# A change to a kernel

A Trainium2 kernel in Tile. Each change is traced through the code before it is run; then its result is given, and at the end why.

## The inputs

The reference program's inputs, by name, type and shape:

~~~text
L0_attn_x: float32 [8, 512, 256]
L0_attn_w_gate: float32 [256, 4]
L0_attn_w_q: float32 [256, 128]
L0_attn_w_k: float32 [4, 256, 128]
L0_attn_w_v: float32 [4, 256, 256]
L0_attn_w_gk1: float32 [4, 256, 16]
L0_attn_w_gk2: float32 [4, 16, 128]
L0_attn_b_gk: float32 [4, 128]
L0_attn_w_ks: float32 [256, 128]
L0_attn_w_vs: float32 [256, 256]
L0_attn_w_gk1s: float32 [256, 16]
L0_attn_w_gk2s: float32 [16, 128]
L0_attn_b_gks: float32 [128]
L0_attn_w_g: float32 [256, 256]
L0_attn_w_o: float32 [256, 256]
L0_attn_norm_w: float32 [64]
L0_ffn_Ws: float32 [256, 8]
L0_ffn_bs: float32 [8]
L0_ffn_W1: float32 [8, 256, 1024]
L0_ffn_b1: float32 [8, 1024]
L0_ffn_W2: float32 [8, 1024, 256]
L0_ffn_b2: float32 [8, 256]
~~~

## The kernel

This version passes the check below. Parts that the changes do not touch are left out, as marked.

~~~python
from contextlib import ExitStack
import concourse.bass as bass
import concourse.tile as tile
from concourse import mybir
from concourse._compat import with_exitstack
F32 = mybir.dt.float32
I32 = mybir.dt.int32
BF16 = mybir.dt.bfloat16
AF = mybir.ActivationFunctionType
ALU = mybir.AluOpType
AX = mybir.AxisListType
P = 128
B, S, D = 8, 512, 256
NC = S // P
# ... lines 15 to 17 left out
H, HK, HV = 4, 32, 64
DK, DV = H * HK, H * HV
M = 4
# ... lines 21 to 27 left out
CH = 64
# ... lines 29 to 35 left out
E, F = 8, 1024
K = N // E
NJ = K // P
NF = F // P
ROW = D + E
# ... lines 41 to 75 left out
def _constants():
# ... lines 77 to 79 left out
    c = {
# ... lines 81 to 95 left out
        "apart": np.tile((np.arange(S) % CH != 0)[None, :], (P, 1)),
# ... lines 97 to 144 left out
):
    nc = tc.nc
    PSUM = bass.MemoryType.PSUM
    out_rows = out.rearrange("b s d -> (b s) d")
# ... lines 149 to 156 left out
    def aux(name):
        return psum["mm"].tile([P, 512], F32, tag="aux", bufs=2, name=name)
    def acc_bank(name):
        return psum["acc"].tile([P, 512], F32, tag="acc", name=name)
    def two_banks(name):
        return psum["mm"].tile([P, 2, 512], F32, tag="pair", bufs=1, name=name)
# ... lines 163 to 165 left out
    keep = cpool.tile([P, CH], I32, name="keep")
# ... lines 167 to 170 left out
    ident, ones = C("ident"), C("ones")
    mhalf = cpool.tile([P, H * NC], F32, name="mhalf")
    nc.gpsimd.memset(mhalf, -0.5)
    rows = dpool.tile([N, ROW], F32, name="rows")
    rows_v = rows.rearrange("(n p) f -> p n f", p=P)
    prob = cpool.tile([P, 2, E, NT // 2], F32, name="prob")
    nc.scalar.preload_act_table_set("natural_log_exp_and_others")
    def inv_sqrt(pool, sums, scale, n, name):
        v = pool.tile([P, n], F32, tag="isq_v", name=f"isq_v_{name}")
        nc.vector.tensor_scalar(v, sums, scale, EPS, ALU.mult, ALU.add)
        r = pool.tile([P, n], F32, tag="isq_r", name=f"isq_r_{name}")
        nc.gpsimd.tensor_tensor(r, v, mhalf[:, :n], ALU.pow)
        return r
    def moments(pool, src, name):
        n = src.shape[1]
        st = pool.tile([P, n, 6], F32, tag="ln_st", name=f"ln_st_{name}")
        mv = pool.tile([P, n, 2], F32, tag="ln_mv", name=f"ln_mv_{name}")
        for c in range(n):
            nc.vector.bn_stats(st[:, c, :], src[:, c, :])
            nc.vector.bn_aggr(mv[:, c, :], st[:, c, :])
        return mv, inv_sqrt(pool, mv[:, :, 1], 1.0, n, f"ln_{name}")
    def normalised(src, dst, mv, r):
        for c in range(src.shape[1]):
            nc.vector.tensor_scalar(
                dst[:, c, 0:D], src[:, c, :], mv[:, c, 0:1], r[:, c : c + 1], ALU.subtract, ALU.mult
# ... lines 196 to 198 left out
    def transposed(dst, src, name, bank=aux):
        for k in range(2):
            tp = bank(f"tp_{name}_{k}")
            for c in range(NC):
                nc.tensor.transpose(tp[:, c * P : (c + 1) * P], src[:, c, k * P : (k + 1) * P], ident)
            if k == 0:
                nc.vector.tensor_copy(dst[:, k, :], tp)
            else:
                nc.scalar.copy(dst[:, k, :], tp)
    wp = ctx.enter_context(tc.tile_pool(name="wp", bufs=1))
    wg = wp.tile([P, 2, DV + M], F32, name="wg")
# ... lines 210 to 248 left out
    def gate_and_logits(bp, sp, up, b, xnT):
        gate = bp.tile([P, NC, DV], F32, tag="gate", name=f"gate_{b}")
# ... lines 251 to 264 left out
            ls = up.tile([P, NC // 2 * DV], F32, tag="sq", name=f"ls_{b}_{i}")
# ... lines 266 to 273 left out
    def routing(sp, b, lg):
# ... lines 275 to 282 left out
        ahead = sp.tile([P, NC, M, M], F32, tag="ahead", name=f"ahead_{b}")
        tie = sp.tile([P, NC, M, M], F32, tag="tie", name=f"tie_{b}")
# ... lines 285 to 320 left out
    def head_norms(sp, up, b, halves):
        ms = sp.tile([P, NC, H], F32, tag="ms", name=f"ms_{b}")
        for i in range(NC // 2):
            sq = up.tile([P, 2, DV], F32, tag="sq", name=f"sq_{b}_{i}")
# ... lines 325 to 332 left out
    def projected_out(up, b, xt, halves, gate, ri):
        for i in range(NC // 2):
            og = up.tile([P, 2, DV], F32, tag="og", name=f"og_{b}_{i}")
# ... lines 336 to 342 left out
            tp = aux(f"otp_{b}_{i}")
# ... lines 344 to 348 left out
            ot = up.tile([P, 4 * P], F32, tag="ot", name=f"ot_{b}_{i}")
# ... lines 350 to 363 left out
    def expert_inputs(bp, sp, b, xt):
        xr = bp.tile([P, NC, ROW], F32, tag="xn", name=f"xr_{b}")
# ... lines 366 to 368 left out
        rp = aux(f"rp_{b}")
# ... lines 370 to 378 left out
        re = sp.tile([P, NC, E], F32, tag="re", name=f"re_{b}")
# ... lines 380 to 385 left out
        rm = sp.tile([P, NC], F32, tag="rm", name=f"rm_{b}")
        nc.vector.tensor_reduce(rm, re, AX.X, ALU.max)
        nc.vector.tensor_tensor(re, re, rm.unsqueeze(2).to_broadcast([P, NC, E]), ALU.subtract)
        nc.scalar.activation(re, re, AF.Exp)
        nc.vector.tensor_reduce(rm, re, AX.X, ALU.add)
        nc.vector.reciprocal(rm, rm)
        nc.vector.tensor_tensor(xr[:, :, D:], re, rm.unsqueeze(2).to_broadcast([P, NC, E]), ALU.mult)
        lo = b * NC % (NT // 2)
        nc.vector.tensor_copy(prob[:, b * 2 // B, :, lo : lo + NC].rearrange("p e c -> p c e"), xr[:, :, D:])
        nc.sync.dma_start(out=rows_v[:, b * NC : (b + 1) * NC, :], in_=xr)
    def finish(bp, sp, up, b, xt, halves, gate):
        ri = head_norms(sp, up, b, halves)
        projected_out(up, b, xt, halves, gate, ri)
        expert_inputs(bp, sp, b, xt)
    NG = 1 + M // 2
    far = cpool.tile([P, B * NG * NCH], F32, name="far")
    squares = cpool.tile([P, 2 * NS + 1], F32, name="squares")
    def attention_by_chunks():
        with ExitStack() as actx:
            wc = actx.enter_context(tc.tile_pool(name="wc", bufs=1))
# ... lines 406 to 412 stand in the diff
            load(0)
            load_weights()
            at = wc.tile([P, NCH // 2, H, CH], F32, name="at")
            nc.gpsimd.memset(at, 0.0)
            vbuf = [wc.tile([P, NC, 2, DV], F32, name=f"vals{i}") for i in range(2)]
            for t in vbuf:
                for i in range(2):
                    nc.gpsimd.memset(t[(1 - i) * CH : (2 - i) * CH, :, i, :], 0.0)
# ... lines 421 to 428 stand in the diff
            nc.vector.tensor_scalar(row_of, C("token")[:, :NC], 1.0, None, ALU.add)
            wgk = wc.tile([P, 2, NS, DK], F32, name="wgk")
            def low_rank(m):
                tp = bank(f"w1t_{m}")
                for k in range(2):
                    nc.tensor.transpose(tp[:LOW, k * P : (k + 1) * P], wgk1[:, k, m, :], ident)
                w1t = up.tile([LOW, 2 * P], F32, tag="w1t", name=f"w1t_{m}")
                nc.vector.tensor_copy(w1t, tp[:LOW, : 2 * P])
# ... lines 437 to 450 left out
            def turned(dst, src, name, pair=True):
                n = src.shape[1]
                both = two_banks(f"tp_{name}") if pair else None
                for k in range(2):
                    tp = both[:, k, :] if pair else aux(f"tp_{name}_{k}")
                    for c in range(n):
                        nc.tensor.transpose(tp[:, c * P : (c + 1) * P], src[:, c, k * P : (k + 1) * P], ident)
                    if not pair:
                        nc.scalar.copy(dst[:, k, :], tp[:, : n * P])
                if pair:
                    nc.scalar.copy(dst, both[:, :, : n * P])
            def a_moments(b):
                state[b]["of_a"] = moments(sp, state[b]["x"], f"a{b}")
            def a_rows(b):
                q = state[b]
                q["xn"] = bp.tile([P, NC, D], F32, tag="xn", name=f"xn_{b}")
                normalised(q["x"], q["xn"], *q["of_a"])
                q["xrows"] = dpool.tile([1 + S, D], F32, name=f"xrows_{b}")
                nc.sync.dma_start(out=q["xrows"][0:1, :], in_=zero)
                nc.sync.dma_start(out=q["xrows"][1:, :].rearrange("(c p) d -> p c d", p=P), in_=q["xn"])
                q["yrows"] = dpool.tile([1 + M * CAP, DV], F32, name=f"yrows_{b}")
                nc.sync.dma_start(out=q["yrows"][0:1, :], in_=zero)
            def a_turned(b, pair=True):
                q = state[b]
                q["xT"] = bp.tile([P, 2, S], F32, tag="xT", bufs=4, name=f"xnT_{b}")
# ... lines 476 to 482 stand in the diff
                        nc.tensor.matmul(
                            gp[:, : DV + M],
                            lhsT=q["xT"][:, k, c * P : (c + 1) * P],
# ... lines 486 to 489 left out
                    nc.scalar.copy(q["gate"][:, c, :], gp[:, : DV + M])
            def silu_log(b, i):
                q = state[b]
                ls = q["ls", i] = up.tile([P, NC // 2, DV], F32, tag="sq", name=f"ls_{b}_{i}")
                nc.scalar.activation(ls, q["gate"][:, 2 * i : 2 * i + 2, :DV], AF.Abs)
                nc.scalar.activation(ls, ls, AF.Exp, scale=-1.0)
                nc.scalar.activation(ls, ls, AF.Ln, bias=1.0)
            def silu_sum(b, i):
                q = state[b]
                ls = q["ls", i]
                nc.vector.scalar_tensor_tensor(ls, q["gate"][:, 2 * i : 2 * i + 2, :DV], 0.0, ls, ALU.min, ALU.subtract)
            def silu_exp(b, i):
                nc.scalar.activation(state[b]["ls", i], state[b]["ls", i], AF.Exp)
            def silu(b, i):
                q = state[b]
                gf = q["gate"][:, 2 * i : 2 * i + 2, :DV]
                nc.vector.tensor_tensor(gf, gf, q["ls", i], ALU.mult)
            def chosen(b):
                q = state[b]
                lg_in = q["gate"][:, :, DV:]
                mx = sp.tile([P, NC], F32, tag="mx", name=f"mx_{b}")
                nc.vector.tensor_reduce(mx, lg_in, AX.X, ALU.max)
                lg = sp.tile([P, NC, M], F32, tag="lg", name=f"lg_{b}")
                nc.vector.tensor_tensor(lg, lg_in, mx.unsqueeze(2).to_broadcast([P, NC, M]), ALU.subtract)
                nc.vector.tensor_scalar(lg, lg, LN_TINY, None, ALU.max)
                q["ex"] = sp.tile([P, NC, M], F32, tag="ex", name=f"ex_{b}")
# ... lines 516 to 523 stand in the diff
                nc.vector.tensor_tensor(
                    tie.rearrange("p c m j -> p c (m j)"), tie.rearrange("p c m j -> p c (m j)"), lower, ALU.mult
                )
                nc.vector.tensor_tensor(ahead, ahead, tie, ALU.add)
                sel = q["sel"] = sp.tile([P, NC, M], F32, tag="sel", name=f"sel_{b}")
                nc.vector.tensor_reduce(sel, ahead, AX.X, ALU.add)
# ... lines 530 to 534 left out
            def counted(b):
                q = state[b]
# ... lines 537 to 616 left out
            def kept_tokens(b, *pairs):
                q = state[b]
                for n in pairs:
                    if n % 2 == 0:
                        q["xc", n // 2] = bp.tile([P, NC, D], F32, tag="xc", name=f"xc_{b}_{n // 2}")
                    src = bp.tile([P, 2], I32, tag="src", bufs=4, name=f"src_{b}_{n}")
# ... lines 623 to 625 left out
            def output_places(b):
                q = state[b]
# ... lines 628 to 631 left out
                nc.vector.tensor_reduce(tot, rw, AX.X, ALU.add)
                nc.vector.reciprocal(tot, tot)
                nc.vector.tensor_tensor(rw, rw, tot.unsqueeze(2).to_broadcast([P, NC, M]), ALU.mult)
                nc.vector.tensor_tensor(rw, rw, kept, ALU.mult)
                at_row = sp.tile([P, NC, M], F32, tag="at_row", name=f"at_row_{b}")
                nc.vector.tensor_tensor(
                    at_row, kept, C("first_row").unsqueeze(1).to_broadcast([P, NC, M]), ALU.mult
                )
                nc.vector.tensor_tensor(at_row, at_row, minus, ALU.subtract)
                two = sp.tile([P, 2, NC], F32, tag="two", bufs=3, name=f"two_{b}")
                nc.vector.tensor_reduce(two[:, 0, :], at_row, AX.X, ALU.max)
                nc.vector.tensor_reduce(two[:, 1, :], at_row, AX.X, ALU.add)
                nc.vector.tensor_tensor(two[:, 1, :], two[:, 1, :], two[:, 0, :], ALU.subtract)
                q["two"] = two
                wts = q["wts"] = bp.tile([P, 2, NC], F32, tag="wts", name=f"wts_{b}")
                nc.vector.tensor_tensor(
                    at_row, at_row, two[:, 0, :].unsqueeze(2).to_broadcast([P, NC, M]), ALU.is_equal
                )
                nc.vector.tensor_tensor(at_row, at_row, rw, ALU.mult)
                nc.vector.tensor_reduce(wts[:, 0, :], at_row, AX.X, ALU.add)
                nc.vector.tensor_reduce(wts[:, 1, :], rw, AX.X, ALU.add)
                nc.vector.tensor_tensor(wts[:, 1, :], wts[:, 1, :], wts[:, 0, :], ALU.subtract)
            def outputs_of(b, *tiles):
                q = state[b]
                for c in tiles:
                    y = q["y", c] = bp.tile([P, 2, DV], F32, tag="y", bufs=NC, name=f"y_{b}_{c}")
                    dst = bp.tile([P, 2], I32, tag="dst", bufs=4, name=f"dst_{b}_{c}")
                    nc.vector.tensor_copy(dst, q["two"][:, :, c])
                    for i in range(2):
                        gathered(y[:, i, :], q["yrows"], dst[:, i : i + 1])
            HALVES = range(NC // 2)
            def combined(b, halves=HALVES):
                q = state[b]
                for j in halves:
                    for c in (2 * j, 2 * j + 1):
                        o = q["o"][:, c, :]
                        for i in range(2):
                            nc.vector.scalar_tensor_tensor(
                                o, q["y", c][:, i, :], q["wts"][:, i, c : c + 1], o, ALU.mult, ALU.add
                            )
# ... lines 672 to 677 stand in the diff
                    ms = sp.tile([P, 2 * H], F32, tag="ms", name=f"ms_{b}_{j}")
                    nc.vector.tensor_reduce(ms, q["sq", j].rearrange("p c (h v) -> p (c h) v", h=H), AX.X, ALU.add)
                    q["ri", j] = inv_sqrt(sp, ms, 1.0 / HV, 2 * H, f"o{b}_{j}")
            def o_gated(b, halves=HALVES):
                q = state[b]
                for j in halves:
                    og = q["og", j] = up.tile([P, 2, DV], F32, tag="og", name=f"og_{b}_{j}")
                    nc.vector.tensor_tensor(
                        og.rearrange("p c (h v) -> p (c h) v", h=H),
                        q["o"][:, 2 * j : 2 * j + 2, :].rearrange("p c (h v) -> p (c h) v", h=H),
                        q["ri", j].unsqueeze(2).to_broadcast([P, 2 * H, HV]),
                        ALU.mult,
                    )
# ... lines 691 to 706 stand in the diff
                    yp = q["yp", j] = aux(f"yp_{b}_{j}")
                    for i in range(2):
                        for k in range(2):
                            n = 2 * i + k
                            nc.tensor.matmul(
                                yp[:, i * D : (i + 1) * D],
                                lhsT=q["ot"][:, j, n * P : (n + 1) * P],
# ... lines 714 to 717 left out
            def residual(b, halves=HALVES):
                q = state[b]
# ... lines 720 to 722 left out
                cs = slice(2 * halves[0], 2 * halves[-1] + 2)
                nc.sync.dma_start(out=out[b].rearrange("(c p) d -> p c d", p=P)[:, cs, :], in_=q["x"][:, cs, :])
            def f_moments(b, halves=HALVES):
                for j in halves:
                    state[b]["of_f", j] = moments(sp, state[b]["x"][:, 2 * j : 2 * j + 2, :], f"f{b}_{j}")
            def f_rows(b, halves=HALVES):
                q = state[b]
                if halves[0] == 0:
                    q["xr"] = bp.tile([P, NC, ROW], F32, tag="xn", name=f"xr_{b}")
                for j in halves:
                    cs = slice(2 * j, 2 * j + 2)
                    normalised(q["x"][:, cs, :], q["xr"][:, cs, :], *q["of_f", j])
            def f_turned(b, halves=HALVES):
                q = state[b]
                if halves[0] == 0:
                    q["xrT"] = bp.tile([P, 2, S], F32, tag="xrT", bufs=1, name=f"xrT_{b}")
                cs = slice(2 * halves[0], 2 * halves[-1] + 2)
# ... lines 740 to 746 stand in the diff
                            rp[:, c * E : (c + 1) * E],
                            lhsT=q["xrT"][:, k, c * P : (c + 1) * P],
                            rhs=wsel[:, k, :],
                            start=(k == 0),
                            stop=(k == 1),
                        )
# ... lines 753 to 773 stand in the diff
                lo = b * NC % (NT // 2) + c0
                nc.vector.tensor_copy(prob[:, b * 2 // B, :, lo : lo + n].rearrange("p e c -> p c e"), xr[:, :, D:])
                nc.sync.dma_start(out=rows_v[:, b * NC + c0 : b * NC + c0 + n, :], in_=xr)
# ... lines 777 to 791 stand in the diff
                    for m, ts in [(M, slice(0, S))] if same else self.mems:
                        for k in range(2):
                            nc.tensor.matmul(
                                pp[:, ts], lhsT=w(k, m), rhs=self.xT[:, k, ts], start=(k == 0), stop=(k == 1)
                            )
                    return pp
                def tokens(self):
                    u = self.u
                    if self.gi == 0:
                        return
                    self.xT = bp.tile([P, 2, S], F32, tag="xT", bufs=4, name=f"xcT_{u}")
                    turned(self.xT, state[self.b]["xc", self.gi - 1], f"c{u}", False)
                def gates(self):
                    u = self.u
                    if self.gi == 0:
                        self.xT = state[self.b]["xT"]
                    zp = self.projected(lambda k, m: wgk[:, k, m, :], "zp", False)
                    self.az = az = up.tile([P, S], F32, tag="az", bufs=1, name=f"az_{u}")
                    self.rz = rz = up.tile([P, S], F32, tag="rz", bufs=1, name=f"rz_{u}")
# ... lines 811 to 816 left out
                def values(self):
                    self.vals = vbuf[self.i % 2]
                    for i in range(NC // 2):
# ... lines 820 to 831 left out
                        for j in range(2):
                            js = slice(j * CH, (j + 1) * CH)
                            nc.scalar.copy(
                                self.vals[js, 2 * i : 2 * i + 2, j, :], vp[js, :].rearrange("p (c f) -> p c f", c=2)
                            )
                def decays(self):
                    u, b, gi = self.u, self.b, self.gi
                    gs, rz = self.az, self.rz
                    nc.vector.tensor_tensor(rz, rz, gs, ALU.add)
                    nc.vector.tensor_tensor_scan(gs, C("apart"), rz, 0.0, ALU.mult, ALU.add)
                    g3 = gs.rearrange("p (c t) -> p c t", t=CH)
                    mid = up.tile([P, NCH], F32, tag="mid", name=f"mid_{u}")
                    nc.vector.tensor_copy(mid, g3[:, :, CH // 2 - 1])
                    nc.vector.tensor_tensor(g3, g3, mid.unsqueeze(2).to_broadcast([P, NCH, CH]), ALU.subtract)
                    self.ka = up.tile([P, S], F32, tag="ka", bufs=1, name=f"ka_{u}")
                    nc.scalar.activation(self.ka, gs, AF.Exp, scale=1.0 / GATE_NORM)
                    self.qa = up.tile([P, S], F32, tag="qa", name=f"qa_{u}")
                    nc.scalar.activation(self.qa, gs, AF.Exp, scale=-1.0 / GATE_NORM)
                    lo = (b * NG + gi) * NCH
                    nc.vector.tensor_tensor(far[:, lo : lo + NCH], mid, g3[:, :, CH - 1], ALU.max)
                    self.wm = wms[gi]
                    step = up.tile([P, NCH], F32, tag="step", name=f"step_{u}")
                    nc.vector.tensor_tensor(step[:, : NCH - 1], g3[:, : NCH - 1, CH - 1], mid[:, 1:], ALU.add)
                    r = len(self.runs)
                    used = NCH // r - 1
                    nc.scalar.activation(
                        self.wm.rearrange("p v (r c) -> p v r c", r=r)[:, :, :, :used],
                        step.rearrange("p (r c) -> p r c", r=r)[:, :, :used].unsqueeze(1).to_broadcast([P, HV, r, used]),
# ... lines 860 to 867 left out
                def heads_apart(self):
                    self.qh = qh = up.tile([P, 2, S], F32, tag="qh", name=f"qh_{self.u}")
                    for i in range(2):
                        nc.scalar.activation(qh[:, i, :], self.qa, AF.Copy, scale=C("odd")[:, i : i + 1])
                def scores(self):
                    u, ka = self.u, self.ka
                    pair = two_banks(f"sc_{u}")
                    sc = [pair[:, g, :].rearrange("p (n h t) -> p n h t", h=2, t=CH) for g in range(2)]
                    half = CH // 2
                    for c in range(NCH):
                        i, p = c % 2, c // 2
                        for r in range(2):
                            lo = c * CH + r * half
                            js = slice(i * CH + r * half, i * CH + (r + 1) * half)
# ... lines 882 to 895 left out
                def turned_keys(self):
                    tp = bank(f"ktp_{self.u}")
# ... lines 898 to 901 left out
                def direct(self):
                    self.op = [acc_bank(f"op_{self.u}_{g}").rearrange("p (n f) -> p n f", f=P) for g in range(2)]
                    for i in range(2):
                        for c in range(NCH):
                            p, js = c // 2, slice(c % 2 * CH, (c % 2 + 1) * CH)
                            for g in range(2):
                                h = 2 * g + i
                                nc.tensor.matmul(
# ... lines 910 to 914 left out
                                    skip_group_check=True,
                                )
                def states(self):
# ... lines 918 to 920 left out
                    for p in range(NC):
                        for h in range(H):
                            hs = slice(h * HK, (h + 1) * HK)
                            nc.tensor.matmul(
                                kvs[hs, 2 * p : 2 * p + 2, :],
                                lhsT=kn[:, p * P + h * HK : p * P + (h + 1) * HK],
                                rhs=vals[:, p, :, h * HV : (h + 1) * HV],
# ... lines 928 to 930 left out
                    us = up.tile([P, HV, NCH], F32, tag="us", bufs=1, name=f"us_{u}")
                    nc.vector.tensor_tensor_scan(
                        us.rearrange("p v c -> p (v c)"),
                        kv,
                        self.wm.rearrange("p v c -> p (v c)"),
# ... lines 936 to 939 left out
                    self.st = up.tile([P, NCH, 2, HV], F32, tag="st", bufs=1, name=f"st_{u}")
                    for i in range(2):
                        nc.scalar.activation(
                            self.st[:, :, i, :], us.rearrange("p v c -> p c v"), AF.Copy, scale=C("odd")[:, i : i + 1]
# ... lines 944 to 949 stand in the diff
                            nc.tensor.matmul(
                                self.op[g][self.half(g, c), c // 2, :],
                                lhsT=self.qa[hs, c * CH : (c + 1) * CH],
                                rhs=self.st[hs, c - 1].rearrange("p i v -> p (i v)"),
                                start=False,
# ... lines 955 to 960 stand in the diff
                        nc.vector.tensor_copy(og[i * CH : (i + 1) * CH, :, P:], self.op[1][self.half(1, i)])
                    if gi == 0:
                        state[b]["o"] = og
                        return
                    nc.sync.dma_start(
                        out=state[b]["yrows"][1 + (gi - 1) * S : 1 + gi * S, :].rearrange("(n p) f -> p n f", p=P), in_=og
                    )
            def weight_square(n):
                w = wq if n == 2 * NS else (wk, wv)[n % 2][:, :, n // 2, :]
                size = 2 * (DV if n % 2 and n < 2 * NS else DK)
# ... lines 971 to 977 stand in the diff
            def put(i, slot, rank, fn, *args):
                slots.setdefault((i, slot), []).append((rank, fn, args))
# ... lines 980 to 995 stand in the diff
                put(i - 2, "A", 1, counted, b)
                put(i - 2, "V", 0, placed, b)
                put(i - 2, "D", 0, who_product, b)
                put(i - 2, "S", 0, own_rows, b)
                put(i - 2, "Y", 0, spread_product, b)
                put(i - 2, "W", 1, kept_rows, b)
                put(i - 2, "W", 1, kept_tokens, b, 0)
                put(i - 2, "W", 6, kept_tokens, b, 1)
                put(i - 1, "V", 3, kept_tokens, b, 2)
# ... lines 1005 to 1033 stand in the diff
                if i > 0:
                    if n:
                        n.gates()
                    run(i, "A")
# ... lines 1038 to 1040 left out
                    run(i, "V")
                g.scores()
                g.turned_keys()
                if i > 0:
                    run(i, "B")
                    if n:
                        n.decays()
                    run(i, "X")
                g.direct()
                run(i, "D")
                g.states()
                run(i, "S")
# ... lines 1053 to 1093 left out
            a_moments(1)
            a_rows(1)
            output_places(0)
            b1p = bank("b1p")
            nc.tensor.transpose(b1p[:, : E * NF], b1r, ident[: E * NF, : E * NF])
            nc.vector.tensor_copy(b1s, b1p[:, : E * NF])
            for i in range(2):
                silu_log(0, i)
                silu_sum(0, i)
                silu_exp(0, i)
                silu(0, i)
            in_turn(groups[0])
# ... lines 1106 to 1119 stand in the diff
            bp = actx.enter_context(tc.tile_pool(name="bpb", bufs=2))
            sp = actx.enter_context(tc.tile_pool(name="spb", bufs=2))
            up = actx.enter_context(tc.tile_pool(name="upb", bufs=1))
            xp = actx.enter_context(tc.tile_pool(name="xpb", bufs=3))
            xs = {0: load_x(xp, 0)}
# ... lines 1125 to 1130 left out
            more = wb_.tile([P, P + DV], F32, name="more")
# ... lines 1132 to 1136 left out
            at = [wb_.tile([P, H, P], F32, name=f"atb{i}") for i in range(n_at)]
            qbd = [wb_.tile([P, H, S], F32, name=f"qbd{i}") for i in range(n_q)]
# ... lines 1139 to 1144 left out
            for b in range(B):
# ... lines 1146 to 1152 left out
                gate, lg = gate_and_logits(bp, sp, up, b, xnT)
# ... lines 1154 to 1190 left out
                for m in range(NS):
# ... lines 1192 to 1269 left out
                    tp = bank(f"ktp_{u}")
# ... lines 1271 to 1274 left out
                    state = [None]
# ... lines 1276 to 1286 left out
                    for c in range(NC):
                        cs = slice(c * P, (c + 1) * P)
# ... lines 1289 to 1292 left out
                        for l, size in enumerate(BLOCKS):
                            n, half = P // size, size // 2
# ... lines 1295 to 1304 left out
                        for l, size in enumerate(BLOCKS):
                            n, half = P // size, size // 2
# ... lines 1307 to 1332 left out
                        for h in range(H):
                            nc.tensor.matmul(
# ... lines 1335 to 1339 left out
                                skip_group_check=True,
                            )
                        if c > 0:
                            nc.tensor.matmul(
# ... lines 1344 to 1348 left out
                                skip_group_check=True,
                            )
                finish(bp, sp, up, b, xt, op, gate)
    def experts(way, beside=None):
        with ExitStack() as ectx:
            tk = ectx.enter_context(tc.tile_pool(name=f"tk{way}", bufs=1))
# ... lines 1355 to 1379 left out
            nc.vector.tensor_copy(same, C("same"))
# ... lines 1381 to 1430 left out
            one = ones[:, 0:1].to_broadcast([P, 2 * P])
# ... lines 1432 to 1482 left out
            idx = tk.tile([P, E * NJ], I32, name=f"idx{way}")
# ... lines 1484 to 1486 left out
            def find_tokens(e):
# ... lines 1488 to 1503 left out
                nc.vector.tensor_scalar(num[:, :, 1, :], oa, C("token")[:, 0:1], None, ALU.mult)
                who = found[e] = bank(f"who_{e}{way}")
                for n in range(NT):
                    j = n % 4
                    nc.tensor.matmul(
# ... lines 1509 to 1513 left out
                        skip_group_check=True,
                    )
            def found_tokens(e):
# ... lines 1517 to 1527 left out
                part = fp.tile([P, 2, NJ], F32, tag="part", name=f"part_{e}{way}")
                nc.vector.tensor_reduce(part, pick.rearrange("p k (u i) -> p k i u", u=4), AX.X, ALU.add)
                nc.vector.scalar_tensor_tensor(
                    idx[:, e * NJ : (e + 1) * NJ], part[:, 0, :], float(P), part[:, 1, :], ALU.mult, ALU.add
                )
            def gather(e, behind=None):
                xg = fp.tile([P, NJ, ROW], F32, tag="xg", name=f"xg_{e}{way}")
                for j in range(NJ):
                    i = e * NJ + j
                    ins = nc.gpsimd.indirect_dma_start(
                        out=xg[:, j, :],
                        out_offset=None,
                        in_=rows,
                        in_offset=bass.IndirectOffsetOnAxis(ap=idx[:, i : i + 1], axis=0),
                    ).ins
# ... lines 1543 to 1548 stand in the diff
                for k in range(2):
                    tp = bank(f"tp_e{e}_{k}{way}")
                    for j in range(NJ):
                        nc.tensor.transpose(
                            tp[:, j * P : (j + 1) * P], xgs[e][:, j, k * P : (k + 1) * P], ident
                        )
                    ins = (nc.vector.tensor_copy if k == 0 else nc.scalar.copy)(xgTs[e][:, k, :], tp).ins
                return ins
            digits(slice(0, 1))
# ... lines 1558 to 1560 left out
            digits(slice(1, E))
# ... lines 1562 to 1564 left out
            for e in range(E):
                if e + 2 < E:
# ... lines 1567 to 1581 left out
                if e + 2 < E:
                    find_tokens(e + 2)
                for j in range(NJ):
                    if j == 1 and e + 2 < E:
                        found_tokens(e + 2)
                    if j == 2 and e + 1 < E:
                        turned_tokens(e + 1)
                    yp = aux(f"eyp_{e}_{j}{way}")
                    for f in range(NF):
                        nc.tensor.matmul(
                            yp[:, :D],
                            lhsT=hT[:, f, j * P : (j + 1) * P],
                            rhs=w2[:, f, :],
                            start=(f == 0),
                            stop=(f == NF - 1),
                        )
# ... lines 1598 to 1611 stand in the diff
        nc.vector.tensor_reduce(bad[:, 0:1], far, AX.X, ALU.max)
        nc.vector.tensor_scalar(bad[:, 0:1], bad[:, 0:1], REACH * GATE_NORM, None, ALU.is_gt)
        nc.vector.tensor_reduce(bad[:, 1:2], squares, AX.X, ALU.add)
        n_bad = bank("n_bad")
# ... lines 1616 to 1618 left out
    with ExitStack() as pctx:
        psum_pools(pctx, "", 2)
        attention_by_chunks()
        experts("", first_way_failed)
    n = nc.values_load(bad_i[0:1, 0:1], min_val=0, max_val=P + 1)
    with tc.If(n > 0), ExitStack() as pctx:
        psum_pools(pctx, "_2", 4)
        attention_by_blocks()
        experts("_2")
# ... lines 1628 to 1673 left out
~~~

## The check

Each version is built for the chip and then run in the instruction-level simulator with its race detector on. The run must end, and the outputs must be finite and agree with the reference within bounds. A version can fail by a data race, a semaphore race, a deadlock, NaN or inf, wrong values, a read of memory that it has not written, or a refusal by the build. The simulator fills memory that was never written with NaN and refuses most reads of bytes that still belong to an earlier tile. Tile gives a tile its slot at its first write; tiles of one tag take their slots in the order in which the code first writes them, while other ready work may be reordered; a deadlock over slots is found when the kernel is built.

## Change 1, to the kernel above

~~~diff
--- before.py
+++ after.py
@@ -406,7 +406,7 @@
             bp = actx.enter_context(tc.tile_pool(name="bp", bufs=2))
             sp = actx.enter_context(tc.tile_pool(name="sp", bufs=2))
             up = actx.enter_context(tc.tile_pool(name="up", bufs=2))
-            xp = actx.enter_context(tc.tile_pool(name="xp", bufs=4))
+            xp = actx.enter_context(tc.tile_pool(name="xp", bufs=5))
             state = [{} for _ in range(B)]
             def load(b):
                 state[b]["x"] = load_x(xp, b)
@@ -421,8 +421,7 @@
             wms = [wc.tile([P, HV, NCH], F32, name=f"wm{i}") for i in range(NG)]
             for t in wms:
                 nc.gpsimd.memset(t, 0.0)
-            zero = wc.tile([1, D], F32, name="zero")
-            nc.gpsimd.memset(zero, 0.0)
+            zero = vbuf[0][CH : CH + 1, 0, 0, :]
             nbgk = wc.tile([P, NS], F32, name="nbgk")
             nc.vector.tensor_scalar(nbgk, bgk, -1.0, None, ALU.mult)
             row_of = wc.tile([P, NC], F32, name="row_of")
@@ -476,7 +475,7 @@
                 turned(q["xT"], q["xn"], f"a{b}", pair)
             def gate_products(b):
                 q = state[b]
-                q["gate"] = bp.tile([P, NC, DV + M], F32, tag="gate", bufs=3, name=f"gate_{b}")
+                q["gate"] = bp.tile([P, NC, DV + M], F32, tag="gate", bufs=4, name=f"gate_{b}")
                 for c in range(NC):
                     gp = aux(f"gp_{b}_{c}")
                     for k in range(2):
@@ -516,8 +515,8 @@
                 nc.scalar.activation(q["ex"], lg, AF.Exp)
                 other = lg.unsqueeze(2).to_broadcast([P, NC, M, M])
                 own = lg.unsqueeze(3).to_broadcast([P, NC, M, M])
-                ahead = sp.tile([P, NC, M, M], F32, tag="ahead", name=f"ahead_{b}")
-                tie = sp.tile([P, NC, M, M], F32, tag="tie", name=f"tie_{b}")
+                ahead = sp.tile([P, NC, M, M], F32, tag="ahead", bufs=1, name=f"ahead_{b}")
+                tie = sp.tile([P, NC, M, M], F32, tag="tie", bufs=1, name=f"tie_{b}")
                 nc.vector.tensor_tensor(ahead, other, own, ALU.is_gt)
                 nc.vector.tensor_tensor(tie, other, own, ALU.is_equal)
                 lower = C("lower").unsqueeze(1).to_broadcast([P, NC, M * M])
@@ -672,6 +671,34 @@
                     sq = q["sq", j] = up.tile([P, 2, DV], F32, tag="sq", name=f"sq_{b}_{j}")
                     half = q["o"][:, 2 * j : 2 * j + 2, :]
                     nc.gpsimd.tensor_tensor(sq, half, half, ALU.mult)
+            def y_sums(b, *tiles):
+                q = state[b]
+                if tiles[0] == 0:
+                    q["ysum"] = bp.tile([P, NC, DV], F32, tag="o_s", name=f"ysum_{b}")
+                for c in tiles:
+                    y = q["y", c]
+                    nc.vector.tensor_scalar(y[:, 0, :], y[:, 0, :], q["wts"][:, 0, c : c + 1], None, ALU.mult)
+                    nc.vector.scalar_tensor_tensor(
+                        q["ysum"][:, c, :], y[:, 1, :], q["wts"][:, 1, c : c + 1], y[:, 0, :], ALU.mult, ALU.add
+                    )
+            def squares_and_gates(b, halves=HALVES):
+                q = state[b]
+                for j in halves:
+                    cs = slice(2 * j, 2 * j + 2)
+                    q["sq", j] = up.tile([P, 2, DV], F32, tag="sq", name=f"sq_{b}_{j}")
+                    q["og", j] = up.tile([P, 2, DV], F32, tag="og", name=f"og_{b}_{j}")
+                    for g in range(2):
+                        fs = slice(g * P, (g + 1) * P)
+                        half = q["op"][g][:, cs, :]
+                        nc.scalar.activation(q["sq", j][:, :, fs], half, AF.Square)
+                        nc.vector.tensor_tensor(q["og", j][:, :, fs], half, q["gate"][:, cs, fs], ALU.mult)
+            def o_scaled(b, halves=HALVES):
+                q = state[b]
+                for j in halves:
+                    og = q["og", j].rearrange("p c (h v) -> p (c h) v", h=H)
+                    nc.vector.tensor_tensor(
+                        og, og, q["ri", j].unsqueeze(2).to_broadcast([P, 2 * H, HV]), ALU.mult
+                    )
             def o_norms(b, halves=HALVES):
                 q = state[b]
                 for j in halves:
@@ -691,16 +718,20 @@
                     nc.vector.tensor_tensor(og, og, q["gate"][:, 2 * j : 2 * j + 2, :DV], ALU.mult)
             def o_turned(b, halves=HALVES):
                 q = state[b]
-                both = two_banks(f"otp_{b}_{halves[0]}")
+                apart = b >= B - 2
                 if halves[0] == 0:
                     q["ot"] = up.tile([P, 2, 4 * P], F32, tag="ot", bufs=1, name=f"ot_{b}")
+                both = None if apart else two_banks(f"otp_{b}")
                 for j in halves:
+                    tp = aux(f"otp_{b}_{j}") if apart else both[:, j, :]
                     for n in range(4):
                         nc.tensor.transpose(
-                            both[:, j, n * P : (n + 1) * P], q["og", j][:, n // 2, n % 2 * P : (n % 2 + 1) * P], ident
+                            tp[:, n * P : (n + 1) * P], q["og", j][:, n // 2, n % 2 * P : (n % 2 + 1) * P], ident
                         )
-                js = slice(halves[0], halves[-1] + 1)
-                nc.scalar.copy(q["ot"][:, js, :], both[:, js, :])
+                    if apart:
+                        nc.scalar.copy(q["ot"][:, j, :], tp)
+                if not apart:
+                    nc.scalar.copy(q["ot"], both)
             def o_projected(b, halves=HALVES):
                 q = state[b]
                 for j in halves:
@@ -740,7 +771,7 @@
                 turned(q["xrT"][:, :, cs.start * P : cs.stop * P], q["xr"][:, cs, :], f"f{b}_{halves[0]}")
             def f_logits(b, halves=HALVES):
                 q = state[b]
-                rp = q["rp"] = aux(f"rp_{b}_{halves[0]}")
+                rp = q["rp", halves[0]] = aux(f"rp_{b}_{halves[0]}")
                 for c in range(2 * halves[0], 2 * halves[-1] + 2):
                     for k in range(2):
                         nc.tensor.matmul(
@@ -753,21 +784,21 @@
             def f_exps(b, halves=HALVES):
                 q = state[b]
                 c0, n = 2 * halves[0], 2 * len(halves)
-                re = q["re"] = sp.tile([P, n, E], F32, tag="re", name=f"re_{b}_{c0}")
+                re = q["re", halves[0]] = sp.tile([P, n, E], F32, tag="re", name=f"re_{b}_{c0}")
                 nc.vector.tensor_tensor(
                     re,
-                    q["rp"][:, c0 * E : (c0 + n) * E].rearrange("p (c e) -> p c e", c=n),
+                    q["rp", halves[0]][:, c0 * E : (c0 + n) * E].rearrange("p (c e) -> p c e", c=n),
                     bsel.unsqueeze(1).to_broadcast([P, n, E]),
                     ALU.add,
                 )
-                rm = q["rm"] = sp.tile([P, n], F32, tag="rm", name=f"rm_{b}_{c0}")
+                rm = q["rm", halves[0]] = sp.tile([P, n], F32, tag="rm", name=f"rm_{b}_{c0}")
                 nc.vector.tensor_reduce(rm, re, AX.X, ALU.max)
                 nc.vector.tensor_tensor(re, re, rm.unsqueeze(2).to_broadcast([P, n, E]), ALU.subtract)
                 nc.scalar.activation(re, re, AF.Exp)
             def f_shares(b, halves=HALVES):
                 q = state[b]
                 c0, n = 2 * halves[0], 2 * len(halves)
-                re, rm, xr = q["re"], q["rm"], q["xr"][:, c0 : c0 + n, :]
+                re, rm, xr = q["re", halves[0]], q["rm", halves[0]], q["xr"][:, c0 : c0 + n, :]
                 nc.vector.tensor_reduce(rm, re, AX.X, ALU.add)
                 nc.vector.reciprocal(rm, rm)
                 nc.vector.tensor_tensor(xr[:, :, D:], re, rm.unsqueeze(2).to_broadcast([P, n, E]), ALU.mult)
@@ -777,15 +808,15 @@
             class Group:
                 def __init__(self, i, b, gi):
                     self.i, self.b, self.gi = i, b, gi
+                    self.sums = gi == 0 and b >= B - 2
                     self.u = f"{b}_{gi}"
                     if gi == 0:
                         self.mems, self.runs = [(M, slice(0, S))], [range(NCH)]
                     else:
                         self.mems = [(2 * gi - 2 + i, slice(i * CAP, (i + 1) * CAP)) for i in range(2)]
                         self.runs = [range(i * NCH // 2, (i + 1) * NCH // 2) for i in range(2)]
-                @staticmethod
-                def half(g, c):
-                    i = c % 2 if g == 0 else 1 - c % 2
+                def half(self, g, c):
+                    i = c % 2 if g == 0 or self.sums else 1 - c % 2
                     return slice(i * CH, (i + 1) * CH)
                 def projected(self, w, name, same):
                     pp = bank(f"{name}_{self.u}")
@@ -944,6 +975,16 @@
                         )
                 def carried(self):
                     u, b, gi = self.u, self.b, self.gi
+                    if self.sums:
+                        for g in range(2):
+                            nc.tensor.matmul(
+                                self.op[g],
+                                lhsT=ident,
+                                rhs=state[b]["ysum"][:, :, g * P : (g + 1) * P],
+                                start=False,
+                                stop=False,
+                                skip_group_check=True,
+                            )
                     for c in (c for run in self.runs for c in run[1:]):
                         for g in range(2):
                             hs = slice(g * P // 2, (g + 1) * P // 2)
@@ -955,6 +996,9 @@
                                 stop=True,
                                 skip_group_check=True,
                             )
+                    if self.sums:
+                        state[b]["op"] = self.op
+                        return
                     og = bp.tile([P, NC, DV], F32, tag="o_s" if gi == 0 else "o_m", name=f"o_{u}")
                     nc.scalar.copy(og[:, :, :P], self.op[0])
                     for i in range(2):
@@ -971,7 +1015,8 @@
                 sq = up.tile([P, 2 * DV], F32, tag="og", name=f"wsq_{n}")
                 sqv = sq[:, :size].rearrange("p (k f) -> p k f", k=2)
                 nc.scalar.activation(sqv, w, AF.Square, accum_out=squares[:, n : n + 1])
-            kinds = [(b, gi) for b in range(B - 1) for gi in range(NG)] + [(B - 1, gi) for gi in (1, 2, 0)]
+            kinds = [(b, gi) for b in range(B - 2) for gi in range(NG)]
+            kinds += [(b, gi) for b in (B - 2, B - 1) for gi in (1, 2)] + [(B - 2, 0), (B - 1, 0)]
             groups = [Group(i, *kind) for i, kind in enumerate(kinds)]
             n_groups = len(groups)
             slots = {}
@@ -980,16 +1025,18 @@
             def run(i, slot):
                 for _, fn, args in sorted(slots.pop((i, slot), []), key=lambda w: w[0]):
                     fn(*args)
+            def at_group(b, gi):
+                return kinds.index((b, gi))
             for g in groups[2:]:
                 put(g.i - 2, "B", 0, g.tokens)
             for n in range(2 * NS + 1):
                 put(n + 1, "X", 9, weight_square, n)
             for b in range(1, B):
-                i = NG * b - (b == B - 1)
+                i = at_group(b, 1) - 1
                 if b > 1:
-                    put(NG * b - 6, "W", 1, load, b)
-                    put(NG * b - 5, "W", 4, a_moments, b)
-                    put(NG * b - 5, "W", 9, a_rows, b)
+                    put(i - 6, "W", 1, load, b)
+                    put(i - 5, "W", 4, a_moments, b)
+                    put(i - 5, "W", 9, a_rows, b)
                 put(i - 3, "A", 0, a_turned, b, b < B - 1)
                 put(i - 3, "B", 1, gate_products, b)
                 put(i - 3, "W", 2, chosen, b)
@@ -1005,29 +1052,45 @@
                 put(i - 1, "W", 0, kept_tokens, b, 3)
                 put(i - 2, "W", 5, output_places, b)
                 for n in range(2):
-                    put(NG * b - 2, "X", 2, silu_log, b, n)
-                    put(NG * b - 2, "W", 7, silu_sum, b, n)
-                    put(NG * b - 1, "X", 2, silu_exp, b, n)
-                    put(NG * b - 1, "W", 1, silu, b, n)
-            for b in range(B - 1):
-                i = NG * b + 2
+                    put(i - 2, "X", 2, silu_log, b, n)
+                    put(i - 2, "W", 7, silu_sum, b, n)
+                    put(i - 1, "X", 2, silu_exp, b, n)
+                    put(i - 1, "W", 1, silu, b, n)
+            for b in range(B):
+                i = at_group(b, 2)
                 put(i, "W", 8, outputs_of, b, 0)
                 put(i + 1, "V", 3, outputs_of, b, 1)
                 put(i + 1, "X", 0, outputs_of, b, 2)
                 put(i + 1, "Y", 1, outputs_of, b, 3)
-                put(i + 1, "W", 4, combined, b)
-                put(i + 2, "V", 1, o_norms, b)
-                put(i + 2, "W", 2, o_gated, b)
-                put(i + 3, "A", 1, o_turned, b)
-                put(i + 3, "B", 2, o_projected, b)
-                put(i + 3, "W", 2, residual, b)
-                put(i + 3, "W", 3, f_moments, b)
-                put(i + 4, "W", 0, f_rows, b)
-                put(i + 5, "A", 0, f_turned, b)
-                put(i + 5, "B", 2, f_logits, b)
-                put(i + 5, "W", 0, f_exps, b)
-                put(i + 5, "W", 3, f_shares, b)
-            put(n_groups - 2, "W", 9, outputs_of, B - 1, *range(NC))
+                if b < B - 2:
+                    put(i + 1, "W", 4, combined, b)
+                    put(i + 2, "V", 1, o_norms, b)
+                    put(i + 2, "W", 2, o_gated, b)
+                    put(i + 3, "A", 1, o_turned, b)
+                    put(i + 3, "B", 2, o_projected, b)
+                    put(i + 3, "W", 2, residual, b)
+                    put(i + 3, "W", 3, f_moments, b)
+                    put(i + 4, "W", 0, f_rows, b)
+                    put(i + 5, "A", 0, f_turned, b)
+                    put(i + 5, "B", 2, f_logits, b)
+                    put(i + 5, "W", 0, f_exps, b)
+                    put(i + 5, "W", 3, f_shares, b)
+            b, i = B - 2, at_group(B - 2, 0)
+            put(i - 1, "W", 5, y_sums, b, 0, 1)
+            put(i, "V", 0, y_sums, b, 2, 3)
+            put(i, "W", 1, squares_and_gates, b)
+            put(i, "W", 2, o_norms, b)
+            put(i + 1, "V", 0, y_sums, B - 1, 0, 1)
+            put(i + 1, "B", 0, o_scaled, b)
+            put(i + 1, "D", 0, y_sums, B - 1, 2, 3)
+            put(i + 1, "S", 0, o_turned, b)
+            put(i + 1, "Y", 0, o_projected, b)
+            put(i + 1, "Y", 1, residual, b)
+            put(i + 1, "Y", 2, f_moments, b)
+            for n, work in enumerate((f_rows, f_turned, f_logits, f_exps, f_shares)):
+                put(i + 1, "W", 1 + n, work, b)
+            for n in HALVES:
+                put(i + 1, "W", 0, squares_and_gates, B - 1, range(n, n + 1))
             def in_turn(g):
                 i = g.i
                 n = groups[i + 1] if i + 1 < n_groups else None
@@ -1106,14 +1169,13 @@
             with tc.manual_schedule():
                 for g in groups[1:]:
                     in_turn(g)
-            for i, slot in sorted(slots):
-                run(i, slot)
-            for work in (combined, o_norms, o_gated, o_turned, o_projected, residual, f_moments, f_rows, f_turned):
-                for j in HALVES:
-                    work(B - 1, range(j, j + 1))
-            for j in HALVES:
-                for work in (f_logits, f_exps, f_shares):
-                    work(B - 1, range(j, j + 1))
+                assert not slots
+                for work in (
+                    o_norms, o_scaled, o_turned, o_projected, residual,
+                    f_moments, f_rows, f_turned, f_logits, f_exps, f_shares,
+                ):
+                    for j in HALVES:
+                        work(B - 1, range(j, j + 1))
     def attention_by_blocks():
         with ExitStack() as actx:
             wb_ = actx.enter_context(tc.tile_pool(name="wb", bufs=1))
@@ -1543,6 +1605,22 @@
                     if behind is not None:
                         tc.add_manual_dep(ins, behind.name, mybir.DependencyInfo(mybir.DependencyClass.Sync, mybir.DependencyReason.DATA), reason="not beside the first expert's begin")
                 return xg
+            added = {}
+            def add_to_tokens(e, j, y):
+                i = e * NJ + j
+                ins = nc.gpsimd.indirect_dma_start(
+                    out=out_rows,
+                    out_offset=bass.IndirectOffsetOnAxis(ap=idx[:, i : i + 1], axis=0),
+                    in_=y,
+                    in_offset=None,
+                    compute_op=ALU.add,
+                ).ins
+                for k in range(j):
+                    tc.declare_no_dep(ins, added[e, k], reason="tokens of one expert differ")
+                for k in range(NJ):
+                    if e > 0:
+                        tc.add_manual_dep(ins, added[e - 1, k].name, mybir.DependencyInfo(mybir.DependencyClass.Sync, mybir.DependencyReason.DATA), reason="a token may have both experts")
+                added[e, j] = ins
             xgs, xgTs = {}, {}
             def turned_tokens(e):
                 xgTs[e] = fp.tile([P, 2, K], F32, tag="xgT", name=f"xgT_{e}{way}")
@@ -1598,14 +1676,7 @@
                     y = yo.tile([P, D], F32, tag="y", name=f"y_{e}_{j}{way}")
                     nc.vector.tensor_tensor(y, yp[:, :D], b2s[:, e, :], ALU.add)
                     nc.vector.tensor_scalar(y, y, xg[:, j, D + e : D + e + 1], None, ALU.mult)
-                    i = e * NJ + j
-                    nc.gpsimd.indirect_dma_start(
-                        out=out_rows,
-                        out_offset=bass.IndirectOffsetOnAxis(ap=idx[:, i : i + 1], axis=0),
-                        in_=y,
-                        in_offset=None,
-                        compute_op=ALU.add,
-                    )
+                    add_to_tokens(e, j, y)
     bad = cpool.tile([P, 2], F32, name="bad")
     bad_i = cpool.tile([P, 1], I32, name="bad_i")
     def first_way_failed():
~~~

### Trace

1. Hunks in order.
- Pool `xp` goes from 4 to 5 buffers.
- `zero` becomes row 64 of `vbuf[0]`, columns `[0, 0, :]`.
- `gate` goes from 3 to 4 buffers; `ahead` and `tie` drop to 1.
- New `y_sums` (tag `o_s`), `squares_and_gates` (tags `sq`, `og`, reads PSUM `op`) and `o_scaled`.
- `o_turned` uses `aux` banks for b >= 6, else the pair.
- `rp`, `re`, `rm` are keyed by half.
- `Group.sums`, `half` and `carried` add an identity product of `ysum` into `op`.
- `kinds` is reordered; `i = at_group(b, 1) - 1` replaces `NG * b - (b == B - 1)`, and the `silu` slots now hang on `i`.
- The tail moves into `manual_schedule`.
- `add_to_tokens` drops dependencies within an expert and adds Sync ones between experts.

2. Does `zero` hold zeros? For `i = 0` the memset covers partitions 64 to 127 with index 0. `values` writes `self.vals[js, ..., j, :]`: j=0 touches partitions 0 to 63, j=1 touches 64 to 127 at index 1. Partition 64 at index 0 is never written again. The shape is [1, 256], and DV = 256 = D. This closes.

3. New operands. `nc.vector.tensor_tensor(q["og", j][:, :, fs], half, q["gate"][:, cs, fs], ALU.mult)` has one PSUM input, of shape [128, 2, 128], and the Trainium skill's PSUM page allows VectorE one. ScalarE reads the same bank for the square; Tile serializes two engines on one bank. The identity product writes 4 x 128 = 512 fp32 columns, one bank, with `start=False`, onto elements that `direct` wrote first. With `sums`, `half` places g=1 in the same rows as g=0, the layout that `ysum` has; the matching placement in `direct` is in left-out lines. No fault shows here.

4. The group numbers. b = 0..5 gives indices 0 to 17. Then (6,1)=18, (6,2)=19, (7,1)=20, (7,2)=21, (6,0)=22, (7,0)=23. So `i` is 3b for b = 1..5, 17 for b = 6 (it was 18) and 19 for b = 7 (it was 20). Everything preparing batch 6 moves one group earlier. The work finishing batches 0 to 5 stays at `at_group(b, 2)` = 3b+2 plus offsets, so it does not move. Which tags carry both kinds of work?

5. `gate`: gate_7 is first written at 19-3 = 16, slot B. With 3 buffers it would need gate_4, last read by `o_gated(4)` at 16 W, later than B. With 4 it needs gate_3, last read at 13. This closes. `xp` with 5: load(7) is at 13 W and takes the place of x_2, whose last reader `f_rows(2)` is at 8+4 = 12. This closes too.

6. `y`, 4 buffers: y_7_0 at 21 W8 follows `y_sums(6, 0, 1)` at 21 W5, and y_7_2 at 22 X0 follows `y_sums(6, 2, 3)` at 22 V0. `xc`, 2 buffers: xc_7_0 at 17 W1 follows `tokens` of group 18, put at 16 B. `two`, 3 buffers, has room. These close.

7. `sq` in `up`, 2 buffers, is shared by `ls` (from `silu_log`) and `sq` (from `combined`). An ordinary batch first, b = 5, i = 15: `silu_log(5, 0)` and `(5, 1)` at 13 X, last use `silu` at 14 W1. `combined(3)` at 11+1 = 12 W4 writes sq_3, read by `o_norms(3)` at 13 V1, before 13 X. Next, `combined(4)` at 15 W4 finds both slots free after 14 W1. No cycle.

8. Batch 6, i = 17: `put(i - 2, "X", 2, silu_log, b, n)` lands at 15 X. Both `ls_6_0` and `ls_6_1` take the two slots there. Their last uses are `silu_exp` at 16 X and `nc.vector.tensor_tensor(gf, gf, q["ls", i], ALU.mult)` in `silu` at 16 W1. Before the change these were at 16 X, 17 X and 17 W1.

9. What else takes a `sq` slot in between? `combined(4)` is at `at_group(4, 2) + 1` = 15, W4: `sq = q["sq", j] = up.tile([P, 2, DV], F32, tag="sq", ...)`, first written by `nc.gpsimd.tensor_tensor(sq, half, half, ALU.mult)`. `run(i, "X")` precedes `g.direct()` and `run(i, "D")` in the printed body; the call of W is in left-out lines, after the printed calls. So sq_4_0 comes after both `ls_6` tiles and must wait until `ls_6_0` is released, at 16 W1.

10. Can 16 W1 be reached? `put(i + 2, "V", 1, o_norms, b)` places `o_norms(4)` at 16 V1. Its first instruction is `nc.vector.tensor_reduce(ms, q["sq", j]...)` on VectorE, reading sq_4_0. V runs before W within group 16, so on VectorE this reduction stands ahead of the `silu(6)` product. The reduction waits for the GpSimd square, the square waits for the slot of `ls_6_0`, and the slot waits for the product behind the reduction. The Trainium skill's PSUM page calls the VectorE queue strict FIFO. All groups from 1 on are inside `with tc.manual_schedule():`, so the written order stands. The cycle closes on itself.

11. Could some third buffer break it? `up` is opened with `bufs=2` and neither tile call passes its own `bufs`. Before the change `o_norms(4)` at 16 V preceded `silu_log(6)` at 16 X, so the same two slots sufficed; the one-group shift removes that.

12. A second instance: `wts`, 2 buffers. `output_places(7)` is now at 17 W5 (it was 18 W5). wts_7 needs the slot of wts_5, last read by `combined(5)` at 18 W4. Both are VectorE work, the writer first: another cycle. Before, W4 preceded W5 in group 18.

13. `add_to_tokens`: tokens within one expert are distinct by its stated reason, and Sync dependencies tie each scatter to all four of the previous expert. The `added` keys exist before use. No earlier failure arises there.

14. Forecast: slot waits at groups 15 and 16 on `sq`, and again at 17 and 18 on `wts`, form cycles fixed by written order. They are found while the kernel is built, before any value or race can be seen. The remaining doubt is whether the scheduler may move the `silu(6)` product ahead of the `o_norms(4)` reduction in a manually scheduled stretch. A deadlock is expected.

Verdict before the run: it deadlocks (chance of passing: 6 in 100).

### Result

The version deadlocked.

~~~text
DeadlockException: Deadlock detected!
Tile ln_mv_a7_4592 (needed by I-4594, InstBNStatsAggregate from kernel.py::190) is waiting for a slot of tag 'ln_mv' of pool 'sp' (bufs=2); all of that tag's slots are held by ln_mv_f3_0_4572, ln_mv_f3_1_4582.
If the tiles on a line above must be live at the same time, raise bufs= for their tag or give some of them another tag.
  line 1741, in kernel: with _tile.TileContext(nc) as tc:
~~~

## Trying a fix

Not in the trace: `at_group(7, 1) - 1` is 19, so `a_moments(7)` moves from 16 W4 to 14 W4. `f_moments(3)` at 14 W3 has filled both `ln_mv` slots (and `isq_r`); VectorE frees them in `f_rows(3)` at 15 W0, behind the waiting work. The `f_moments` line must follow `a_rows` at W9; rank 10 suffices without more buffers. Steps 8 to 10 and 12 hold: `silu` goes back to its old slots, `output_places(7)` to group 18. The new `kinds` also makes groups 22 and 23 both `gi` 0: `decays` of 23 overwrites `wms[0]` before `states` of 22 reads it. `wms[1]`, idle after group 20, serves 23: its entry 7 stays zero, entry 3 is rewritten.

~~~diff
--- before.py
+++ after.py
@@ -881,5 +881,5 @@
                     lo = (b * NG + gi) * NCH
                     nc.vector.tensor_tensor(far[:, lo : lo + NCH], mid, g3[:, :, CH - 1], ALU.max)
-                    self.wm = wms[gi]
+                    self.wm = wms[1 if (b, gi) == (B - 1, 0) else gi]
                     step = up.tile([P, NCH], F32, tag="step", name=f"step_{u}")
                     nc.vector.tensor_tensor(step[:, : NCH - 1], g3[:, : NCH - 1, CH - 1], mid[:, 1:], ALU.add)
@@ -1051,10 +1051,10 @@
                 put(i - 1, "V", 3, kept_tokens, b, 2)
                 put(i - 1, "W", 0, kept_tokens, b, 3)
-                put(i - 2, "W", 5, output_places, b)
+                put(i - 2 + (b == B - 1), "W", 5, output_places, b)
                 for n in range(2):
-                    put(i - 2, "X", 2, silu_log, b, n)
-                    put(i - 2, "W", 7, silu_sum, b, n)
-                    put(i - 1, "X", 2, silu_exp, b, n)
-                    put(i - 1, "W", 1, silu, b, n)
+                    put(NG * b - 2, "X", 2, silu_log, b, n)
+                    put(NG * b - 2, "W", 7, silu_sum, b, n)
+                    put(NG * b - 1, "X", 2, silu_exp, b, n)
+                    put(NG * b - 1, "W", 1, silu, b, n)
             for b in range(B):
                 i = at_group(b, 2)
@@ -1070,5 +1070,5 @@
                     put(i + 3, "B", 2, o_projected, b)
                     put(i + 3, "W", 2, residual, b)
-                    put(i + 3, "W", 3, f_moments, b)
+                    put(i + 3, "W", 10, f_moments, b)
                     put(i + 4, "W", 0, f_rows, b)
                     put(i + 5, "A", 0, f_turned, b)
~~~

In group 14 batch 7 releases its moments at W9, before batch 3 takes them at W10. `ls_6` now lies between `sq_4` and `sq_5`, `ls_7` after `sq_5`, and `wts_7` follows `combined(5)`. No buffer is added. The chief doubt is group 17: `o_projected(4)` holds both `aux` banks from B to W2, and the left-out `who_product(7)` or `spread_product(7)` would deadlock if either takes `aux`. The SBUF total is also unseen. A pass is somewhat likelier than not. Chance of passing: 62 in 100.

The patched version deadlocked.

~~~text
DeadlockException: Deadlock detected!
Tile whoc_7_5396 (needed by I-5397, InstMatmult from kernel.py::577) is waiting for a slot of tag 'aux' of pool 'mm' (bufs=2); all of that tag's slots are held by yp_4_0_5337, yp_4_1_5342.
If the tiles on a line above must be live at the same time, raise bufs= for their tag or give some of them another tag.
  line 1741, in kernel: with _tile.TileContext(nc) as tc:
~~~

### A second try, on top of the first

The first try's cause is not contradicted: its `ln_mv` wait is gone, and a second fault that it hid now shows, the one its forecast doubted. `yp_4_0` and `yp_4_1` take both `aux` banks in `o_projected(4)` at 14 + 3 = 17 B2, and only `residual(4)` at 17 W2 frees them. `whoc_7`, by its name likely made in `who_product(7)`, is put at 19 - 2 = 17 D0, between the two; before the change it was at 18. Batches 1 to 6 are counted at 1, 4, 7, 10, 13 and 15, while `o_projected` runs at 5, 8, 11, 14, 17 and 20: only batch 7 meets it. `residual` needs nothing later than `o_projected`, so B3 frees both banks before D; no PSUM bank need be added.

~~~diff
--- before.py
+++ after.py
@@ -1069,5 +1069,5 @@
                     put(i + 3, "A", 1, o_turned, b)
                     put(i + 3, "B", 2, o_projected, b)
-                    put(i + 3, "W", 2, residual, b)
+                    put(i + 3, "B", 3, residual, b)
                     put(i + 3, "W", 10, f_moments, b)
                     put(i + 4, "W", 0, f_rows, b)
~~~

At 17 the banks are taken at B2 and read at B3, so D and Y find them free. `f_moments` at W10 still follows the sum, and the output DMA only starts earlier in the written order. In other groups the move merely shortens a hold. What remains is unseen: left-out tiles of batches 6 and 7, now two groups apart, the SBUF total, and the race check on the scatters. A pass is likelier than not. Chance of passing: 73 in 100.

The patched version passed the check.

The run confirms that neither slot wait is left and that the values agree; the patched version was not run on a chip. The `silu`, `output_places` and `wms` hunks were tested by no run alone. The patch cures the fault. "The `f_moments` line must follow `a_rows`" is too strong: three tiles are live in group 14, so by the count `bufs=3` for `ln_mv` and `isq_r` would also serve; no run tried it. The function that makes `whoc_7`, what `residual` needs, and that it is the last reader of `yp` were guessed from left-out lines. Given up: the earlier slots of `silu` and `output_places(7)`.

## Why change 1 failed

A tile keeps its slot until its last use, so under `tc.manual_schedule()` that use may not have to wait for the write that needs the slot, either as later work of the same engine or through the work between them. For `ln_mv` both stand on VectorE in printed code; for `aux` the work between `whoc_7` and `residual` is partly in left-out lines. Before the change, `put(NG * b - 5, "W", 4, a_moments, b)` fell, for `b = 7`, at 16 W4, after `f_rows(3)` and before `f_moments(4)` at 17 W3. PSUM banks obey the same rule; group 18, where `who_product(7)` stood before, has no `o_projected`.

On a chip. The build stops while the instructions are being ordered, so no program exists and nothing reaches a chip.

The trace in hindsight. The forecast was right. It rested on other cycles than the one that stopped the build: steps 8 to 10 decided on `sq`, but the first message names `ln_mv`, one group earlier.

Step 14's "They are found while the kernel is built" is false of this build, which stops in group 14 before it reaches `sq` or `wts`. Step 7's "finds both slots free after 14 W1" is false in this version, since by step 8 `ls_6_0` and `ls_6_1` take both at 15 X. Step 1 names only the `silu` slots as now hung on `i`; `load`, `a_moments` and `a_rows` are too, and for batch 7 they move by two groups. Step 4 computes the needed i = 19, but the trace never applies it to `a_moments(7)`. It also leaves `aux` uncounted, and does not ask what two neighbouring groups with `gi` 0 do to `wms[0]`.

The `sq` and `wts` cycles recount correctly, but no run showed them, since the first build stopped earlier and the first try already mended both. The patched version has neither: it puts `silu` back on `NG * b`, and `output_places(7)` at 18 W5, after `combined(5)` at W4.

Step 9 rested on left-out lines for the place of W. The results settle step 14's doubt only for `ln_mv` and `aux`.

To carry over. When a reordering moves a batch's preparation to earlier slots of a manually scheduled stretch, list for every shared tag, including PSUM banks and small tiles made inside helpers such as `moments`, the first write and last read by group and slot. Count how many tiles are live at once against `bufs`. For buffers picked by an index, such as `wms[gi]`, check that no other group now writes the same one between a group's write and that group's last read.
